# A change to a kernel

A Trainium2 kernel in raw Bass. Each change is traced through the code before it is run; then its result is given, and at the end why.

## The inputs

From the reference program:

~~~python
kernel_name = 'mk_xattn_ffn_d4_seqx_r8_c27f85'
~~~

The reference program's inputs, by name, type and shape:

~~~text
x: float32 [4, 512, 128]
ctx_768: float32 [4, 77, 96]
mask_BxS2_bf1: bool [4, 77]
L0_xattn_Wq: float32 [128, 1024]
L0_xattn_Wk: float32 [96, 1024]
L0_xattn_Wv: float32 [96, 1024]
L0_xattn_Wo: float32 [1024, 128]
L0_xattn_bo: float32 [128]
L0_ffn_gate_w: float32 [8, 128]
L0_ffn_w1: float32 [8, 128, 128]
L0_ffn_w2: float32 [8, 128, 128]
L0_ffn_w3: float32 [8, 128, 128]
L0_ffn_sw1: float32 [128, 128]
L0_ffn_sw2: float32 [128, 128]
L0_ffn_sw3: float32 [128, 128]
L0_ffn_expert_bias: float32 [8]
L1_xattn_Wq: float32 [128, 1024]
L1_xattn_Wk: float32 [96, 1024]
L1_xattn_Wv: float32 [96, 1024]
L1_xattn_Wo: float32 [1024, 128]
L1_xattn_bo: float32 [128]
L1_ffn_Wr: float32 [128, 8]
L1_ffn_norm_w: float32 [8, 128]
L1_ffn_Wg: float32 [8, 128, 256]
L1_ffn_Wu: float32 [8, 128, 256]
L1_ffn_Wd: float32 [8, 256, 128]
L1_ffn_f_norm: float32 [128]
L1_ffn_fWg: float32 [128, 64]
L1_ffn_fWu: float32 [128, 64]
L1_ffn_fWd: float32 [64, 128]
L2_xattn_g_norm: float32 [128]
L2_xattn_null_kv: float32 [2, 64]
L2_xattn_Wq: float32 [128, 1024]
L2_xattn_Wkv: float32 [96, 2048]
L2_xattn_Wout: float32 [1024, 128]
L2_xattn_g_out: float32 [128]
L2_ffn_gate_w: float32 [8, 128]
L2_ffn_lb_bias: float32 [8]
L2_ffn_expert_gate_w: float32 [8, 64, 128]
L2_ffn_expert_up_w: float32 [8, 64, 128]
L2_ffn_expert_down_w: float32 [8, 128, 64]
L2_ffn_shared_gate_w: float32 [128, 128]
L2_ffn_shared_up_w: float32 [128, 128]
L2_ffn_shared_down_w: float32 [128, 128]
L3_xattn_wq: float32 [128, 128]
L3_xattn_bq: float32 [128]
L3_xattn_wk: float32 [128, 96]
L3_xattn_bk: float32 [128]
L3_xattn_wv: float32 [128, 96]
L3_xattn_bv: float32 [128]
L3_xattn_wo: float32 [128, 128]
L3_xattn_bo: float32 [128]
L3_ffn_ln_gamma: float32 [128]
L3_ffn_ln_beta: float32 [128]
L3_ffn_router_w: float32 [8, 128]
L3_ffn_w12: float32 [8, 1024, 128]
L3_ffn_w3: float32 [8, 128, 512]
~~~

## The kernel

This version passes the check below. Parts that the changes do not touch are left out, as marked.

~~~python
from contextlib import ExitStack
import numpy as np
import concourse.bass as bass
from concourse import mybir
# ... lines 5 to 10 stand in the diff
P = 128
B, S, D, CD, NK = 4, 512, 128, 96, 77
T = B * S // P
TPB = S // P
E = 8
NTOK = B * S
# ... lines 17 to 24 stand in the diff
PER = [2, 1, 2, 16]
CHUNKS = [8, 8, 8, 1]
HALVES = [2, 1, 2, 2]
# ... lines 28 to 31 left out
KMAX = NK + 1
UNIT0 = [T * sum(HALVES[:l]) for l in range(4)]
PADV = 128
# ... lines 35 to 62 stand in the diff
        def sem(name):
            return ctx.enter_context(nc.semaphore(name))
        X = sb("X", [P, T, D])
        XTA = sb("XTA", [P, NTOK])
        AW = sb("AW", [P, 4096])
        G = sb("G", [P, B * 16 * KMAX])
        VW = sb("VW", [P, B, 10, D])
# ... lines 70 to 76 stand in the diff
        MK = sb("MK", [1, B * KMAX], U8)
        MB = sb("MB", [1, B, 8, KMAX], BF16)
# ... lines 79 to 82 left out
        ST = sb("ST", [P, T, 6])
        SM = sb("SM", [P, 16, T])
# ... lines 85 to 87 left out
        PR = sb("PR", [P, 4, 8 * KMAX])
# ... lines 89 to 97 left out
        GS = sb("GS", [P, 2, 512])
        HS = sb("HS", [P, 2, 512])
        RT = sb("RT", [P, 12, T, E])
        RC = sb("RC", [P, 2, 24, E])
        W9 = sb("W9", [P, T, EB])
        S9 = sb("S9", [P, T, EB])
        W2 = sb("W2", [P, 4, E])
        PS = ctx.enter_context(nc.psum_tensor("PS", [P, 8, 512], F32))
        ident = CN[:, C_ID:C_ID + P]
        ones = CN[:, C_ONE:C_ONE + P]
        before = CN[:, C_TRI:C_TRI + P]
        iota = CN[:, C_IOTA:C_IOTA + T * E].rearrange("p (t e) -> p t e", e=E)
# ... lines 110 to 115 stand in the diff
        zeroed, mask_made, nh_made = sem("zeroed"), sem("mask_made"), sem("nh_made")
        stats_done, var_ready, pow_ready, rstd_ready = sem("stats_done"), sem("var_ready"), sem("pow_ready"), sem("rstd_ready")
        p_mm, p_ev, vb_ready = sem("p_mm"), sem("p_ev"), sem("vb_ready")
        vb_zero, null_in, gk_done = sem("vb_zero"), sem("null_in"), sem("gk_done")
        xn_ready, xt_ready, xtb_ready = sem("xn_ready"), sem("xt_ready"), sem("xtb_ready")
        q_ready, qtb_ready = sem("q_ready"), sem("qtb_ready")
        score_ready, max_ready, sub_ready, exp_ready = sem("score_ready"), sem("max_ready"), sem("sub_ready"), sem("exp_ready")
# ... lines 123 to 128 stand in the diff
        e_up, e_act, e_mul, e_down, e_acc = sem("e_up"), sem("e_act"), sem("e_mul"), sem("e_down"), sem("e_acc")
        t_in, t_up, t_act, t_mul, t_tr, t_ev, t_out, t_upd = (sem(n) for n in (
            "t_in", "t_up", "t_act", "t_mul", "t_tr", "t_ev", "t_out", "t_upd"))
        xres_done = sem("xres_done")
# ... lines 133 to 138 left out
        def wait(eng, s, v):
            if isinstance(v, int) and v <= 0:
                return
            eng.wait_ge(s, v)
# ... lines 143 to 153 left out
        def in_groups(eng, l, body):
# ... lines 155 to 157 left out
            with eng.Fori(peel, T // n - 1) as i:
                for k in range(n):
# ... lines 160 to 165 stand in the diff
            return (ph - n) % GROUP[l]
        def last(t):
# ... lines 168 to 170 left out
        def windows(l, r, m):
            wide = PER[l] * KEYS[l]
# ... lines 173 to 179 left out
        PREP0 = [sum(sum(prep_counts(m)) for m in range(l)) for l in range(5)]
        @block.sync
        def _(sp):
            sp.dma_start(CT[:, :], ctxT).then_inc(const_in, 16)
            sp.dma_start(CN[:, :], consts).then_inc(const_in, 16)
            sp.dma_start(BO[:, :], rows).then_inc(const_in, 16)
            sp.dma_start(MK[:, :], mask).then_inc(const_in, 16)
# ... lines 187 to 206 stand in the diff
        @block.tensor
        def _(pe):
            mm = nc.tensor.matmul
            def prep(l, between):
                k, g, v, vw = prep_counts(l)
                n0 = PREP0[l]
# ... lines 213 to 255 left out
            def attention(l):
# ... lines 257 to 350 left out
                for t in range(T - lag, T):
                    for hf in range(H):
                        transpose_p(t, t % GROUP[l], hf, lambda: pe.wait_ge(xtb_ready, t0 + T))
# ... lines 354 to 360 stand in the diff
                    for t in range(b * TPB, (b + 1) * TPB):
                        op = mm(PS[:, 3, t * E:(t + 1) * E], XTA[:, t * P:(t + 1) * P], fbuf[:, 0:E], start=True, stop=True)
                    op.then_inc(f_gate, 1)
                for b in range(B):
                    pe.wait_ge(f_xn, T * l + (b + 1) * TPB)
# ... lines 366 to 384 left out
            def experts0():
                pe.wait_ge(p_ev, PREP0[2])
                pe.wait_ge(r_done, 1)
                def up(t, par, g):
                    n = t * 3 + g
                    if g == 0:
                        pe.wait_ge(t_in, t + 1)
                    wait(pe, t_mul, n - 1)
                    q = (par * 3 + g) % 2
                    mm(PS[:, 2 * q, 0:384], XTB[:, par, :], FA[:, F0["up"] + g * 768:F0["up"] + g * 768 + 384], start=True, stop=True)
                    mm(PS[:, 2 * q + 1, 0:384], XTB[:, par, :], FA[:, F0["up"] + g * 768 + 384:F0["up"] + g * 768 + 768],
                       start=True, stop=True).then_inc(t_up, 1)
                def turn(t, par, g):
                    n = t * 3 + g
                    q = (par * 3 + g) % 2
                    pe.wait_ge(t_mul, n + 1)
                    wait(pe, t_ev, n)
                    for k in range(3):
                        op = mm(PS[:, 4, k * P:(k + 1) * P], HS[:, q, k * P:(k + 1) * P], ident, is_transpose=True, start=True, stop=True)
                    op.then_inc(t_tr, 1)
                def down(t, par, g):
                    n = t * 3 + g
                    if g == 0:
                            wait_from(pe, stats_done, 2 * T, t - 1)
                    pe.wait_ge(t_ev, n + 1)
                    for k in range(3):
                        e = g * 3 + k
                        op = mm(PS[:, 6 + par, 0:D], PT[:, k, :], FA[:, F0["down"] + e * P:F0["down"] + (e + 1) * P],
                                start=(e == 0), stop=(e == EB - 1))
                    if g == 2:
                        op.then_inc(t_out, 1)
                def before_by_two(t, par, g):
                    return (t, par, 0) if g == 2 else (t - 1, 1 - par, g + 1)
                def body(t, par):
                    for g in range(3):
                        late = not (isinstance(t, int) and t == 0 and g < 2)
                        if late:
                            turn(*before_by_two(t, par, g))
                        up(t, par, g)
                        if late:
                            down(*before_by_two(t, par, g))
                in_pairs(pe, body)
                for g in (1, 2):
                    turn(T - 1, 1, g)
                    down(T - 1, 1, g)
            def experts(l):
# ... lines 431 to 465 stand in the diff
                        if n:
                            down(b, n - 1)
# ... lines 468 to 473 stand in the diff
                front(l)
                if l < 3:
                    prep(l + 1, lambda: router(l))
                else:
# ... lines 478 to 485 stand in the diff
            def prep(l):
                k, g, v, vw = prep_counts(l)
                slot = [PREP0[l]]
                def bank():
                    slot[0] += 1
                    act.wait_ge(p_mm, slot[0])
# ... lines 492 to 568 left out
            def front(l):
                if l == 3:
                    act.wait_ge(fw_in[3], 16)
                for b in range(B):
# ... lines 573 to 580 stand in the diff
                if l == 0:
                    act.wait_ge(f_gate, B)
                    A(RT[:, 0, :, :], PS[:, 3, 0:T * E].rearrange("p (t e) -> p t e", e=E), ACT.Exp, scale=-1.0).then_inc(r_exp, 1)
# ... lines 584 to 589 left out
            def experts0():
                def gate(t, par, g):
                    n = t * 3 + g
                    q = (par * 3 + g) % 2
                    act.wait_ge(t_up, n + 1)
                    wait(act, t_mul, n - 1)
                    for k in range(3):
                        op = A(GS[:, q, k * P:(k + 1) * P], PS[:, 2 * q, k * P:(k + 1) * P], ACT.Silu,
                               scale=S9[:, t, g * 3 + k:g * 3 + k + 1])
                    op.then_inc(t_act, 1)
# ... lines 600 to 604 left out
                def body(t, par):
                    for g in range(3):
                        if not (isinstance(t, int) and t == 0 and g < 2):
                            ev(*((t, par, 0) if g == 2 else (t - 1, 1 - par, g + 1)))
                        gate(t, par, g)
                in_pairs(act, body)
# ... lines 611 to 627 stand in the diff
            prep(0)
            for l in range(4):
# ... lines 630 to 632 left out
                if l < 3:
# ... lines 634 to 641 stand in the diff
            def powers(l, stage):
# ... lines 643 to 646 left out
            def prep(l):
# ... lines 648 to 651 left out
                if l == 2:
                    pool.wait_ge(vb_ready, B * 2)
                    g.tensor_copy(KV[:, :, B * NK:B * NK + 1], null_k.unsqueeze(1).to_broadcast([P, 8, 1])).then_inc(null_in, 1)
                    pool.wait_ge(null_in, 1)
                    for hh in range(2):
                        r = 64 * hh
                        c = PADV + hh * KEYS[2]
                        g.tensor_copy(VB[r:r + 64, :, c:c + 1], CN[r:r + 64, C_COL + 2:C_COL + 3].unsqueeze(1).to_broadcast([64, 8, 1])).then_inc(null_in, 1)
# ... lines 660 to 670 stand in the diff
                def normalise(t, ph, hf):
                    u = t * H + hf
# ... lines 673 to 675 left out
                    g.tensor_tensor(p, p, RI[:, q, :].unsqueeze(2).to_broadcast([P, 8, KEYS[l]]), ALU.mult).then_inc(prob_ready, 1)
# ... lines 677 to 679 left out
                def body(t, ph):
                    if l == 2 and not (isinstance(t, int) and t <= lag):
                        o_pow(t - lag - 1, (ph + 1) % 2)
                    for hf in range(H):
                        normalise(t, ph, hf)
# ... lines 685 to 688 left out
            def experts0():
                def body(t, par):
                    wait(pool, t_up, 3 * (t - 1))
                    src = XTA[:, at(t * P, P)]
# ... lines 693 to 698 stand in the diff
            prep(0)
            for l in range(4):
# ... lines 701 to 703 left out
                if l < 3:
# ... lines 705 to 710 stand in the diff
            links = [0]
            def link(op):
                links[0] += 1
                op.then_inc(r_chain, 1)
                dve.wait_ge(r_chain, links[0])
            def tt(o, a, b_, op):
                return v.tensor_tensor(o, a, b_, op)
            def ts(o, a, s1, s2, op0, op1=None):
                return v.tensor_scalar(o, a, s1, s2, op0, op1) if op1 is not None else v.tensor_scalar(o, a, s1, s2, op0)
# ... lines 720 to 742 left out
            def stats(t):
                v.bn_stats(ST[:, t, :], X[:, t, :]).then_inc(stats_done, 1)
# ... lines 745 to 852 left out
            def wide(a):
                return a.unsqueeze(2).to_broadcast([P, T, E])
            def top2(src):
                for k, (val, oh) in enumerate(((13, 1), (14, 2))):
# ... lines 857 to 861 left out
                    if k == 0:
                        link(v.scalar_tensor_tensor(out=RT[:, 4, :, :], in0=RT[:, 1, :, :], scalar=-3e38, in1=src, op0=ALU.mult, op1=ALU.add))
                        src = RT[:, 4, :, :]
            def places():
# ... lines 866 to 872 left out
                for step in (1, 2, 4, 8):
# ... lines 874 to 879 stand in the diff
                dve.wait_ge(f_gate, B * (l + 1))
                dve.wait_ge(fw_in[l], 16)
# ... lines 882 to 892 left out
                if l == 1:
                    link(tt(RT[:, 0, :, :], z, wide(SM[:, 11, :]), ALU.mult))
                    link(v.tensor_reduce(SM[:, 1, :], RT[:, 0, :, :], AX.X, ALU.max))
                    v.tensor_tensor(RT[:, 0, :, :], RT[:, 0, :, :], wide(SM[:, 1, :]), ALU.subtract).then_inc(r_logit, 1)
                    dve.wait_ge(r_exp, 2)
                    link(v.tensor_reduce(SM[:, 1, :], RT[:, 0, :, :], AX.X, ALU.add))
                    link(v.reciprocal(SM[:, 2, :], SM[:, 1, :]))
# ... lines 900 to 913 stand in the diff
                    link(ts(SM[:, 2, :], SM[:, 5, :], 1.0, None, ALU.add))
                    v.tensor_copy(SM[:, 3, :], SM[:, 1, :]).then_inc(r_done, 1)
                if l == 2:
                    v.tensor_tensor(RT[:, 0, :, :], z, FA[:, F2["bias"]:F2["bias"] + T * E].rearrange("p (t e) -> p t e", e=E), ALU.add).then_inc(r_logit, 1)
# ... lines 918 to 937 left out
                if l == 3:
# ... lines 939 to 942 left out
                    link(ts(SM[:, 1, :], SM[:, 12, :], 1.0, 1e-12, ALU.add, ALU.add))
# ... lines 944 to 954 stand in the diff
                    v.tensor_scalar(X[:, t, :], X[:, t, :], SM[:, 2, at(t, 1)], SM[:, 1, at(t, 1)],
                                    ALU.mult, ALU.subtract).then_inc(xres_done, 1)
                dve.wait_ge(xres_done, T)
            def experts0():
                dve.wait_ge(r_done, 1)
# ... lines 960 to 969 left out
                def update(t, par):
                    dve.wait_ge(t_out, t + 1)
                    v.tensor_tensor(X[:, t, :], X[:, t, :], PS[:, 6 + par, 0:D], ALU.add).then_inc(t_upd, 1)
                    dve.wait_ge(t_upd, t + 1)
                    stats(t)
                def body(t, par):
                    for g in range(3):
                        if g == 2 and not (isinstance(t, int) and t == 0):
                            update(t - 1, 1 - par)
                        gated(t, par, g)
                in_pairs(dve, body)
                update(T - 1, 1)
            def experts(l):
                plan = PLANS[l]
                n0, q0 = UP0[l], DOWN0[l]
# ... lines 985 to 1014 stand in the diff
            for h in range(8):
# ... lines 1016 to 1021 left out
            for l in range(4):
# ... lines 1023 to 1028 left out
                    prep(l + 1)
                if l == 1:
# ... lines 1031 to 1038 stand in the diff
    a = {k: np.asarray(v) for k, v in inputs.items()}
    def cols(w):
        o = np.zeros((P, w.shape[1]), w.dtype)
        o[:w.shape[0]] = w
        return o
    def chunks(w):
        return w.reshape(-1, P, w.shape[1]).transpose(1, 0, 2).reshape(P, -1)
# ... lines 1046 to 1050 left out
    aw = [
        attention_weights(a["L0_xattn_Wq"], a["L0_xattn_Wk"], a["L0_xattn_Wv"], a["L0_xattn_Wo"]),
        attention_weights(a["L1_xattn_Wq"], a["L1_xattn_Wk"], a["L1_xattn_Wv"], a["L1_xattn_Wo"]),
        attention_weights(a["L2_xattn_Wq"], l2k, l2v, a["L2_xattn_Wout"]),
        np.concatenate([cols(a["L3_xattn_wk"].T), cols(a["L3_xattn_wv"].T), a["L3_xattn_wq"].T, a["L3_xattn_wo"].T], 1),
    ]
# ... lines 1057 to 1059 left out
    up = np.stack([w1.reshape(P, 3, 384), w3.reshape(P, 3, 384)], 2).reshape(P, -1)
    fw0 = [a["L0_ffn_gate_w"].T, everywhere(np.tile(a["L0_ffn_expert_bias"], T)), up, w2.reshape(P, -1)]
# ... lines 1062 to 1079 stand in the diff
    consts = np.concatenate([
        np.eye(P, dtype=f), np.ones((P, P), f), (i[:, None] < i[None, :]).astype(f),
# ... lines 1082 to 1088 stand in the diff
    data = {"x": a["x"].reshape(NTOK, D), "ctxT": a["ctx_768"].reshape(B * NK, CD).T, "mask": mask,
# ... lines 1090 to 1095 stand in the diff
        v = np.ascontiguousarray(v)
# ... lines 1097 to 1103 stand in the diff
~~~

## The check

Each version is built for the chip and then run in the instruction-level simulator with its race detector on. The run must end, and the outputs must be finite and agree with the reference within bounds. A version can fail by a data race, a semaphore race, a deadlock, NaN or inf, wrong values, a read of memory that it has not written, or a refusal by the build. The simulator fills memory that was never written with NaN and refuses most reads of bytes that still belong to an earlier tile. The race detector takes semaphore waits and drains, with what follows from them, as order. Queue order serves between TensorE's matmuls and transposes, except in the row-tile case below; on another engine it does not order a compute instruction's write after an earlier compute instruction's read, whatever the distance. It also counts as data races, when nothing orders them, two engines on one PSUM bank and 32-partition quadrant, reads included; two matmuls from different row tiles of one tiling mode into one bank and quadrant; and two Pool instructions in which different Q7 cores both read or both write the same 16 partitions, the cores being counted from each operand's start partition. A wait on an engine's compute instruction covers its earlier compute instructions. Most reads of SBUF or PSUM bytes last written under another tensor's name are refused, padding included.

## Change 1, to the kernel above

~~~diff
--- before.py
+++ after.py
@@ -5,6 +5,7 @@
 F32 = mybir.dt.float32
 BF16 = mybir.dt.bfloat16
 U8 = mybir.dt.uint8
+I32 = mybir.dt.int32
 ALU = mybir.AluOpType
 ACT = mybir.ActivationFunctionType
 AX = mybir.AxisListType
@@ -17,8 +18,7 @@
 LN_EPS = 1e-5
 RMS_EPS = 1e-6
 NEG = -3.3e38
-CAP1 = 512
-CAP3 = 640
+CAP = {1: 512, 3: 640}
 CLAMP = 10000.0
 HEADS = [16, 8, 16, 16]
 KEYS = [NK, NK, NK + 1, NK]
@@ -35,28 +35,35 @@
 EB = E + 1
 F0 = dict(gate=0, bias=8, up=136, down=136 + EB * 256)
 F0["end"] = F0["down"] + EB * 128
-F1 = dict(gate=0, norm=8, g=17, u=17 + 17 * 128, down=17 + 34 * 128)
-F1["end"] = F1["down"] + 17 * 128
+F1 = dict(gate=0, norm=8, g=17, u=17 + 128, down=17 + 2 * 128)
+F1["end"] = F1["down"] + 128
 F2 = dict(gate=0, bias=8, g=136, u=136 + 5 * 128, down=136 + 10 * 128)
 F2["end"] = F2["down"] + 5 * 128
-F3 = dict(gate=0, gamma=8, beta=9, g=10, u=10 + 32 * 128, down=10 + 64 * 128)
-F3["end"] = F3["down"] + 32 * 128
+F3 = dict(gate=0, gamma=8, beta=9, end=10)
 FA_COLS = max(F0["end"], F2["end"])
-FB_COLS = max(F1["end"], F3["end"])
 C_ID, C_ONE, C_TRI, C_IOTA, C_BM, C_GO = 0, 128, 256, 384, 512, 528
 C_COL = 528 + 128
-C_END = C_COL + 6
+C_SPARE = C_COL + 6
+C_END = C_SPARE + 2 * T
 PLANS = {
-    1: [(2 * e + c, P, [(e, 0, P, c == 0, c == 1)]) for e in range(E) for c in range(2)] + [(2 * E, P, [(E, 0, P, True, True)])],
-    2: [(c, P, [(2 * c, 0, 64, True, True), (2 * c + 1, 64, P, True, True)]) for c in range(4)] + [(4, P, [(E, 0, P, True, True)])],
-    3: [(4 * e + c, P, [(e, 0, P, c == 0, c == 3)]) for e in range(E) for c in range(4)],
+    1: [(0, [(E, 0, 0, P)])],
+    2: [(c, [(2 * c, 2 * c, 0, 64), (2 * c + 1, 2 * c + 1, 64, P)]) for c in range(4)] + [(4, [(E, E, 0, P)])],
 }
-SUMS = {1: EB, 2: EB, 3: E}
-UP0 = {1: 0, 2: B * len(PLANS[1]), 3: B * (len(PLANS[1]) + len(PLANS[2]))}
-DOWN0 = {1: 0, 2: B * SUMS[1], 3: B * (SUMS[1] + SUMS[2])}
+SUMS = {1: 1, 2: EB}
+HID = {1: 2, 3: 4}
+GROUPS = {1: [4], 3: [3, 2]}
+SLOT_TILES = {l: CAP[l] // P for l in (1, 3)}
+STEPS = {l: HID[l] * len(GROUPS[l]) for l in (1, 3)}
+WCOLS = {l: 3 * HID[l] * P for l in (1, 3)}
+SPARE = 2 * NTOK
+ROUND = {1: 0, 3: 1}
+UP0 = {1: 0, 2: B + E * STEPS[1]}
+SLOT0 = {1: B, 3: B + E * STEPS[1] + B * len(PLANS[2])}
+DOWN0 = {1: 0, 2: B}
+GROUP0 = {1: 0, 3: E * len(GROUPS[1])}
 POWS = [1, 1, 1, 2, 2, 1, 1, 2]
 POW0 = [sum(POWS[:s]) for s in range(8)]
-def fused_decoder_kernel(nc, x, ctxT, mask, consts, rows, aw, fw, out):
+def fused_decoder_kernel(nc, x, ctxT, mask, consts, rows, aw, fw, ew, slots, made, out):
     with ExitStack() as ctx:
         def sb(name, shape, dt=F32):
             return ctx.enter_context(nc.sbuf_tensor(name, shape, dt))
@@ -70,7 +77,15 @@
         KV = sb("KV", [P, 8, B * NK + 1])
         VB = sb("VB", [P, 8, 2 * PADV + 2 * KMAX])
         FA = sb("FA", [P, FA_COLS])
-        FB = sb("FB", [P, FB_COLS])
+        FB = sb("FB", [P, F1["end"]])
+        FC = sb("FC", [P, F3["end"]])
+        WS = sb("WS", [P, 2, WCOLS[3]])
+        XS = sb("XS", [P, 2, SLOT_TILES[3], D])
+        XTS = sb("XTS", [P, 2, CAP[3]])
+        YS = sb("YS", [P, 2, 4, D])
+        YG = sb("YG", [P, 2 * T, D])
+        RK = sb("RK", [P, 4, 2, T])
+        IX = sb("IX", [P, 2, 2 * T], I32)
         CT = sb("CT", [CD, B * NK])
         CN = sb("CN", [P, C_END])
         BO = sb("BO", [1, 3 * 128])
@@ -110,6 +125,8 @@
         headmask = CN[:, C_BM:C_BM + 16]
         g_out = CN[:, C_GO:C_GO + P]
         g_norm, null_k, null_v, bq, bk, bv = (CN[:, C_COL + i:C_COL + i + 1] for i in range(6))
+        spare = CN[:, C_SPARE:C_SPARE + 2 * T].rearrange("p (k t) -> p k t", k=2)
+        gamma, beta = (FC[:, F3[n]:F3[n] + 1] for n in ("gamma", "beta"))
         x_in, const_in, stored = sem("x_in"), sem("const_in"), sem("stored")
         aw_in = [sem(f"aw_in{l}") for l in range(4)]
         fw_in = [sem(f"fw_in{l}") for l in range(4)]
@@ -123,6 +140,11 @@
         sum_ready, inv_ready, prob_ready = sem("sum_ready"), sem("inv_ready"), sem("prob_ready")
         pt_ready, pte_ready, out_ready, upd_done = sem("pt_ready"), sem("pte_ready"), sem("out_ready"), sem("upd_done")
         o_chain, o_eps, o_rstd = sem("o_chain"), sem("o_eps"), sem("o_rstd")
+        zero_made, slots_clear, r_idx, scattered = sem("zero_made"), sem("slots_clear"), sem("r_idx"), sem("scattered")
+        ws_in, xs_in, y_out = ([sem(f"{n}{k}") for k in range(2)] for n in ("ws_in", "xs_in", "y_out"))
+        xs_turned, xts_ready, y_made, ys_ready = sem("xs_turned"), sem("xts_ready"), sem("y_made"), sem("ys_ready")
+        gathered = [sem(f"gathered{b}") for b in range(B)]
+        x_acc = sem("x_acc")
         f_xn, f_xt, f_xta, f_gate = sem("f_xn"), sem("f_xt"), sem("f_xta"), sem("f_gate")
         r_chain, r_logit, r_exp, r_count, r_sums, r_done, wn_done = (
             sem("r_chain"), sem("r_logit"), sem("r_exp"), sem("r_count"), sem("r_sums"), sem("r_done"), sem("wn_done"))
@@ -160,6 +182,15 @@
                     body(n * i + k, k)
             for t in range(T - n, T):
                 body(t, t % n)
+        def in_expert_pairs(eng, body):
+            body(0)
+            with eng.Fori(1, E // 2 - 1) as i:
+                body(2 * i)
+            body(E - 2)
+        def turn_at(l):
+            return max(1, STEPS[l] - 2)
+        def steps_of(l):
+            return [(g, n, sum(GROUPS[l][:g]), c) for g, n in enumerate(GROUPS[l]) for c in range(HID[l])]
         def at(start, n):
             return slice(start, start + n) if isinstance(start, int) else bass.ds(start, n)
         def before_by(l, ph, n):
@@ -187,20 +218,51 @@
             sp.dma_start(AW[:, :], aw[0]).then_inc(aw_in[0], 16)
             sp.dma_start(X[:, :, :], x.rearrange("(t p) d -> p t d", p=P)).then_inc(x_in, 16)
             sp.dma_start(FA[:, 0:F0["end"]], fw[0]).then_inc(fw_in[0], 16)
-            sp.dma_start(FB[:, 0:F1["end"]], fw[1]).then_inc(fw_in[1], 16)
-            for l in range(1, 4):
+            sp.dma_start(FB[:, :], fw[1]).then_inc(fw_in[1], 16)
+            sp.dma_start(FC[:, :], fw[3]).then_inc(fw_in[3], 16)
+            sp.wait_ge(zero_made, 1)
+            for l in (1, 3):
+                sp.dma_start(slots[l].rearrange("(p n) d -> p n d", p=P),
+                             YS[:, 0, 0, :].unsqueeze(1).to_broadcast([P, (E * CAP[l] + SPARE) // P, D])).then_inc(slots_clear, 16)
+            def expert_weights(l, e, k):
+                n = WCOLS[l]
+                sp.dma_start(WS[:, k, 0:n], ew[l].rearrange("(e p) n -> p e n", p=P)[:, e, :]).then_inc(ws_in[k], 16)
+            def expert_slots(l, e, k):
+                n = SLOT_TILES[l]
+                sp.dma_start(XS[:, k, 0:n, :].rearrange("p j d -> p (j d)"),
+                             slots[l][0:E * CAP[l], :].rearrange("(e p j) d -> p e (j d)", p=P, j=n)[:, e, :]).then_inc(xs_in[k], 16)
+            def sparse_experts(l):
+                G = len(GROUPS[l])
+                g0 = GROUP0[l]
+                for k in range(2):
+                    expert_weights(l, k, k)
+                sp.wait_ge(scattered, 16 * 2 * T * (ROUND[l] + 1))
+                for k in range(2):
+                    expert_slots(l, k, k)
+                def pair(e0):
+                    more = not (isinstance(e0, int) and e0 == E - 2)
+                    for k in range(2):
+                        e = e0 + k
+                        for g, n in enumerate(GROUPS[l]):
+                            q, before = (k * G + g) % 2, sum(GROUPS[l][:g])
+                            sp.wait_ge(ys_ready, g0 + e * G + g + 1)
+                            sp.dma_start(made[l].rearrange("(e p j) d -> p e (j d)", p=P, j=SLOT_TILES[l])[:, e, before * D:(before + n) * D],
+                                         YS[:, q, 0:n, :].rearrange("p j d -> p (j d)")).then_inc(y_out[q], 16)
+                        if more:
+                            expert_weights(l, e + 2, k)
+                            expert_slots(l, e + 2, k)
+                in_expert_pairs(sp, pair)
+            for l in (1, 2):
                 sp.wait_ge(p_mm, PREP0[l])
-                n = 4096 if l < 3 else 512
-                sp.dma_start(AW[:, 0:n], aw[l]).then_inc(aw_in[l], 16)
-                if l >= 2:
-                    if l == 2:
-                        sp.wait_ge(t_upd, T)
-                    else:
-                        sp.wait_ge(e_acc, DOWN0[2])
-                    dst = FA if l == 2 else FB
-                    sp.dma_start(dst[:, 0:(F2 if l == 2 else F3)["end"]], fw[l]).then_inc(fw_in[l], 16)
-            with sp.Fori(0, B) as b:
-                sp.wait_ge(e_acc, DOWN0[3] + (b + 1) * SUMS[3])
+                sp.dma_start(AW[:, :], aw[l]).then_inc(aw_in[l], 16)
+            sp.wait_ge(t_upd, T)
+            sp.dma_start(FA[:, 0:F2["end"]], fw[2]).then_inc(fw_in[2], 16)
+            sparse_experts(1)
+            sp.wait_ge(p_mm, PREP0[3])
+            sp.dma_start(AW[:, 0:512], aw[3]).then_inc(aw_in[3], 16)
+            sparse_experts(3)
+            for b in range(B):
+                sp.wait_ge(x_acc, 2 * T + 2 * TPB * (b + 1))
                 sp.dma_start(out.rearrange("(b t p) d -> p b t d", p=P, t=TPB)[:, b, :, :],
                              X[:, :, :].rearrange("p (b t) d -> p b t d", t=TPB)[:, b, :, :]).then_inc(stored, 16)
             sp.wait_ge(stored, 16 * B)
@@ -354,7 +416,7 @@
                         project(t, t % GROUP[l], hf)
             def front(l):
                 pe.wait_ge(fw_in[l], 16)
-                fbuf = FA if l % 2 == 0 else FB
+                fbuf = {1: FB, 3: FC}.get(l, FA)
                 xn = PR[:, :, :].rearrange("p i n -> p (i n)")
                 def gates(b):
                     pe.wait_ge(f_xta, B * l + b + 1)
@@ -431,35 +493,32 @@
                 plan = PLANS[l]
                 n0, q0 = UP0[l], DOWN0[l]
                 N, Q = len(plan), SUMS[l]
-                fbuf = FA if l == 2 else FB
-                fo = {1: F1, 2: F2, 3: F3}[l]
+                fbuf, fo = (FA, F2) if l == 2 else (FB, F1)
                 pe.wait_ge(f_xta, B * (l + 1))
                 pe.wait_ge(r_done, l + 1)
                 if l == 1:
-                    pe.wait_ge(wn_done, 2 * EB)
+                    pe.wait_ge(wn_done, 2)
                 def up(b, n):
-                    c, m, _ = plan[n]
+                    c = plan[n][0]
                     k = n0 + b * N + n
                     if n >= 2:
                         pe.wait_ge(e_mul, k - 1)
                     rhs = XTA[:, bass.ds(b * S, S)]
                     bkp = n % 2
-                    mm(PS[0:m, bkp, :], fbuf[:, fo["g"] + c * P:fo["g"] + c * P + m], rhs, start=True, stop=True)
-                    mm(PS[0:m, 2 + bkp, :], fbuf[:, fo["u"] + c * P:fo["u"] + c * P + m], rhs, start=True, stop=True).then_inc(e_up, 1)
+                    mm(PS[:, bkp, :], fbuf[:, fo["g"] + c * P:fo["g"] + (c + 1) * P], rhs, start=True, stop=True)
+                    mm(PS[:, 2 + bkp, :], fbuf[:, fo["u"] + c * P:fo["u"] + (c + 1) * P], rhs, start=True, stop=True).then_inc(e_up, 1)
                 def down(b, n):
-                    c, m, downs = plan[n]
+                    c, downs = plan[n]
                     k = n0 + b * N + n
                     pe.wait_ge(e_mul, k + 1)
-                    for e, lo, hi, start, stop in downs:
-                        q = q0 + b * Q + e
-                        if start and e >= 2:
-                            pe.wait_ge(e_acc, q - 1)
+                    for e, o, lo, hi in downs:
+                        if o >= 2:
+                            pe.wait_ge(e_acc, q0 + b * Q + o - 1)
                         for j in range(TPB):
-                            op = mm(PS[:, 4 + e % 2, j * P:(j + 1) * P], HS[lo:hi, n % 2, j * P:(j + 1) * P],
+                            op = mm(PS[:, 4 + o % 2, j * P:(j + 1) * P], HS[lo:hi, n % 2, j * P:(j + 1) * P],
                                     fbuf[lo:hi, fo["down"] + c * P:fo["down"] + (c + 1) * P],
-                                    start=(start and j == 0), stop=stop, skip_group_check=True)
-                        if stop:
-                            op.then_inc(e_down, 1)
+                                    start=(j == 0), stop=True, skip_group_check=True)
+                        op.then_inc(e_down, 1)
                 with pe.Fori(0, B) as b:
                     for n in range(N):
                         up(b, n)
@@ -468,6 +527,55 @@
                     down(b, N - 1)
                     pe.wait_ge(e_mul, n0 + (b + 1) * N)
                     pe.wait_ge(e_acc, q0 + (b + 1) * Q)
+            def sparse_experts(l):
+                G, N, H = len(GROUPS[l]), STEPS[l], HID[l]
+                steps, r = steps_of(l), ROUND[l]
+                n0, g0 = SLOT0[l], GROUP0[l]
+                pe.wait_ge(r_done, l + 1)
+                def turn(e, k):
+                    pe.wait_ge(xs_in[k], 16 * (E // 2 * r + (e - k) // 2 + 1) if isinstance(e, int) else 8 * (e - k) + 16 * (E // 2 * r + 1))
+                    wait(pe, xts_ready, E * r + e)
+                    for g, n in enumerate(GROUPS[l]):
+                        for j in range(n):
+                            op = mm(PS[:, 6 + (g if G == 2 else k), j * P:(j + 1) * P], XS[:, k, sum(GROUPS[l][:g]) + j, :], ident,
+                                    is_transpose=True, start=True, stop=True)
+                    op.then_inc(xs_turned, 1)
+                def up(e, k, n):
+                    g, tiles, before, c = steps[n]
+                    q = (k * N + n) % 2
+                    if n == 0:
+                        pe.wait_ge(xts_ready, E * r + e + 1)
+                        pe.wait_ge(ws_in[k], 16 * (E // 2 * r + (e - k) // 2 + 1) if isinstance(e, int) else 8 * (e - k) + 16 * (E // 2 * r + 1))
+                    wait(pe, e_mul, n0 + e * N + n - 1)
+                    rhs = XTS[:, k, before * P:(before + tiles) * P]
+                    mm(PS[:, q, 0:tiles * P], WS[:, k, c * P:(c + 1) * P], rhs, start=True, stop=True)
+                    mm(PS[:, 2 + q, 0:tiles * P], WS[:, k, (H + c) * P:(H + c + 1) * P], rhs, start=True, stop=True).then_inc(e_up, 1)
+                def down(e, k, n):
+                    g, tiles, before, c = steps[n]
+                    q = (k * N + n) % 2
+                    pe.wait_ge(e_mul, n0 + e * N + n + 1)
+                    if c == 0:
+                        wait(pe, ys_ready, g0 + e * G + g - 1)
+                    for j in range(tiles):
+                        op = mm(PS[:, 4 + (k * G + g) % 2, j * P:(j + 1) * P], HS[:, q, j * P:(j + 1) * P],
+                                WS[:, k, (2 * H + c) * P:(2 * H + c + 1) * P],
+                                start=(c == 0 and j == 0), stop=(c == H - 1), skip_group_check=True)
+                    if c == H - 1:
+                        op.then_inc(y_made, 1)
+                def pair(e0):
+                    more = not (isinstance(e0, int) and e0 == E - 2)
+                    for k in range(2):
+                        for n in range(N):
+                            up(e0 + k, k, n)
+                            if n == turn_at(l) and (k == 0 or more):
+                                turn(e0 + k + 1, 1 - k)
+                            if n:
+                                down(e0 + k, k, n - 1)
+                            elif k:
+                                down(e0, 0, N - 1)
+                    down(e0 + 1, 1, N - 1)
+                turn(0, 0)
+                in_expert_pairs(pe, pair)
             prep(0, lambda: None)
             for l in range(4):
                 attention(l)
@@ -478,8 +586,10 @@
                     router(l)
                 if l == 0:
                     experts0()
-                else:
+                if l in (1, 2):
                     experts(l)
+                if l in (1, 3):
+                    sparse_experts(l)
         @block.scalar
         def _(act):
             A = nc.scalar.activation
@@ -573,8 +683,7 @@
                     act.wait_ge(f_xt, B * l + b + 1)
                     dst = XTA[:, b * S:(b + 1) * S]
                     if l == 3:
-                        A(dst, PS[:, 4 + b % 2, :], ACT.Identity, bias=FB[:, F3["beta"]:F3["beta"] + 1],
-                          scale=FB[:, F3["gamma"]:F3["gamma"] + 1]).then_inc(f_xta, 1)
+                        A(dst, PS[:, 4 + b % 2, :], ACT.Identity, bias=beta, scale=gamma).then_inc(f_xta, 1)
                     else:
                         A(dst, PS[:, 4 + b % 2, :], ACT.Copy).then_inc(f_xta, 1)
             def router(l):
@@ -611,17 +720,64 @@
                 ev(T - 1, 1, 1)
                 ev(T - 1, 1, 2)
             def experts(l):
-                plan, n0 = PLANS[l], UP0[l]
-                N = len(plan)
+                n0, N = UP0[l], len(PLANS[l])
                 func = ACT.Gelu if l == 1 else ACT.Silu
                 with act.Fori(0, B) as b:
                     for n in range(N):
-                        m = plan[n][1]
                         act.wait_ge(e_up, n0 + b * N + n + 1)
                         if n >= 2:
                             act.wait_ge(e_mul, n0 + b * N + n - 1)
-                        A(GS[0:m, n % 2, :], PS[0:m, n % 2, :], func).then_inc(e_act, 1)
+                        A(GS[:, n % 2, :], PS[:, n % 2, :], func).then_inc(e_act, 1)
                     act.wait_ge(e_mul, n0 + (b + 1) * N)
+            def sparse_experts(l):
+                G, N = len(GROUPS[l]), STEPS[l]
+                steps, r = steps_of(l), ROUND[l]
+                n0, g0 = SLOT0[l], GROUP0[l]
+                def turned(e, k):
+                    act.wait_ge(xs_turned, E * r + e + 1)
+                    wait(act, e_up, n0 + (e - 1) * N)
+                    for g, tiles in enumerate(GROUPS[l]):
+                        before = sum(GROUPS[l][:g])
+                        dst = XTS[:, k, before * P:(before + tiles) * P]
+                        src = PS[:, 6 + (g if G == 2 else k), 0:tiles * P]
+                        if l == 1:
+                            op = A(dst, src, ACT.Copy, scale=FB[:, at(F1["norm"] + e, 1)])
+                        else:
+                            op = A(dst, src, ACT.Identity, bias=beta, scale=gamma)
+                    op.then_inc(xts_ready, 1)
+                def gate(e, k, n):
+                    tiles, q = steps[n][1], (k * N + n) % 2
+                    act.wait_ge(e_up, n0 + e * N + n + 1)
+                    wait(act, e_mul, n0 + e * N + n - 1)
+                    A(GS[:, q, 0:tiles * P], PS[:, q, 0:tiles * P], ACT.Gelu if l == 1 else ACT.Silu).then_inc(e_act, 1)
+                def output(e0, k, n):
+                    g, tiles, before, c = steps[n]
+                    if c < HID[l] - 1:
+                        return
+                    q = (k * G + g) % 2
+                    act.wait_ge(y_made, g0 + (e0 + k) * G + g + 1)
+                    if l == 1:
+                        if not isinstance(e0, int):
+                            act.wait_ge(y_out[q], 8 * e0)
+                        else:
+                            wait(act, y_out[q], 16 * (e0 // 2))
+                    else:
+                        act.wait_ge(y_out[q], 16 * (E // 2 + k) + 16 * e0)
+                    A(YS[:, q, 0:tiles, :], PS[:, 4 + q, 0:tiles * P].rearrange("p (j d) -> p j d", d=D), ACT.Copy).then_inc(ys_ready, 1)
+                def pair(e0):
+                    more = not (isinstance(e0, int) and e0 == E - 2)
+                    for k in range(2):
+                        for n in range(N):
+                            gate(e0 + k, k, n)
+                            if n == turn_at(l) and (k == 0 or more):
+                                turned(e0 + k + 1, 1 - k)
+                            if n:
+                                output(e0, k, n - 1)
+                            elif k:
+                                output(e0, 0, N - 1)
+                    output(e0, 1, N - 1)
+                turned(0, 0)
+                in_expert_pairs(act, pair)
             act.wait_ge(const_in, 64)
             A(gcol[:, 0:1], g_norm, ACT.Copy, scale=float(SCALE[2])).then_inc(zeroed, 1)
             act.wait_ge(zeroed, 1)
@@ -634,8 +790,10 @@
                     prep(l + 1)
                 if l == 0:
                     experts0()
-                else:
+                if l in (1, 2):
                     experts(l)
+                if l in (1, 3):
+                    sparse_experts(l)
         @block.gpsimd
         def _(pool):
             g = nc.gpsimd
@@ -660,11 +818,9 @@
                         pool.wait_ge(null_in, 2 + hh)
                 if l == 1:
                     pool.wait_ge(fw_in[1], 16)
-                    for e in range(EB):
-                        n = 2 * P if e < E else P // 2
-                        for o in (F1["g"], F1["u"]):
-                            w = FB[:, o + e * 2 * P:o + e * 2 * P + n]
-                            g.tensor_scalar(w, w, FB[:, F1["norm"] + e:F1["norm"] + e + 1], None, ALU.mult).then_inc(wn_done, 1)
+                    for o in (F1["g"], F1["u"]):
+                        w = FB[:, o:o + P]
+                        g.tensor_scalar(w, w, FB[:, F1["norm"] + E:F1["norm"] + EB], None, ALU.mult).then_inc(wn_done, 1)
             def attention(l):
                 H, lag = HALVES[l], LAG[l]
                 u0 = UNIT0[l]
@@ -693,6 +849,24 @@
                     g.tensor_copy(XTB[:, par, :], src).then_inc(t_in, 1)
                 pool.wait_ge(f_xta, B)
                 in_pairs(pool, body)
+            def scatter(l):
+                xn = PR[:, :, :].rearrange("p i n -> p (i n)")
+                pool.wait_ge(slots_clear, 32)
+                pool.wait_ge(r_idx, ROUND[l] + 1)
+                for t in range(T):
+                    for k in range(2):
+                        i = k * T + t
+                        g.indirect_dma_start(slots[l], bass.IndirectOffsetOnAxis(ap=IX[:, 0, i:i + 1], axis=0),
+                                             xn[:, t * P:(t + 1) * P], None).then_inc(scattered, 16)
+            def gather(l):
+                for q in range(2):
+                    pool.wait_ge(y_out[q], 16 * (E // 2 if l == 1 else E // 2 + E))
+                for t in range(T):
+                    for k in range(2):
+                        i = k * T + t
+                        g.indirect_dma_start(YG[:, i, :], None, made[l], bass.IndirectOffsetOnAxis(ap=IX[:, 1, i:i + 1], axis=0)
+                                             ).then_inc(gathered[t // TPB], 16)
+            g.memset(YS[:, :, :, :], 0.0).then_inc(zero_made, 1)
             g.memset(NH[:, :], -0.5).then_inc(nh_made, 1)
             pool.wait_ge(nh_made, 1)
             pool.wait_ge(const_in, 64)
@@ -705,6 +879,9 @@
                     prep(l + 1)
                 if l == 0:
                     experts0()
+                if l in (1, 3):
+                    scatter(l)
+                    gather(l)
         @block.vector
         def _(dve):
             v = nc.vector
@@ -874,6 +1051,21 @@
                     link(tt(RC[:, 1 - a, 8:24, :], RC[:, a, 8:24, :], RC[:, a, 8 - step:24 - step, :], ALU.add))
                     a = 1 - a
                 link(tt(RT[:, 7, :, :], PS[:, 0, 0:T * E].rearrange("p (t e) -> p t e", e=E), RC[:, a, 7:23, :], ALU.add))
+            def slot_rows(l):
+                cap = float(CAP[l])
+                link(ts(RT[:, 8, :, :], RT[:, 7, :, :], cap, None, ALU.is_lt))
+                link(v.scalar_tensor_tensor(out=RT[:, 9, :, :], in0=iota, scalar=cap, in1=RT[:, 7, :, :], op0=ALU.mult, op1=ALU.add))
+                for k in range(2):
+                    link(tt(RT[:, 3, :, :], RT[:, 1 + k, :, :], RT[:, 8, :, :], ALU.mult))
+                    link(v.tensor_reduce(RK[:, 0, k, :], RT[:, 3, :, :], AX.X, ALU.add))
+                    link(tt(RT[:, 3, :, :], RT[:, 3, :, :], RT[:, 9, :, :], ALU.mult))
+                    link(v.tensor_reduce(RK[:, 1, k, :], RT[:, 3, :, :], AX.X, ALU.add))
+                link(ts(RK[:, 2, :, :], RK[:, 0, :, :], -1.0, 1.0, ALU.mult, ALU.add))
+                link(v.scalar_tensor_tensor(out=RK[:, 2, :, :], in0=spare, scalar=float(E * CAP[l]), in1=RK[:, 2, :, :],
+                                            op0=ALU.add, op1=ALU.mult))
+                link(tt(RK[:, 2, :, :], RK[:, 2, :, :], RK[:, 1, :, :], ALU.add))
+                link(v.tensor_copy(IX[:, 0, :], RK[:, 2, :, :].rearrange("p k t -> p (k t)")))
+                v.tensor_copy(IX[:, 1, :], RK[:, 1, :, :].rearrange("p k t -> p (k t)")).then_inc(r_idx, 1)
             counts = [0]
             def router(l):
                 z = PS[:, 3, 0:T * E].rearrange("p (t e) -> p t e", e=E)
@@ -900,14 +1092,12 @@
                     link(tt(RT[:, 6, :, :], RT[:, 0, :, :], wide(SM[:, 2, :]), ALU.mult))
                     top2(RT[:, 6, :, :])
                     places()
-                    link(ts(RT[:, 8, :, :], RT[:, 7, :, :], float(CAP1), None, ALU.is_ge))
-                    link(tt(RT[:, 8, :, :], RT[:, 8, :, :], RT[:, 5, :, :], ALU.mult))
-                    link(v.tensor_reduce(SM[:, 3, :], RT[:, 8, :, :], AX.X, ALU.max))
-                    link(ts(SM[:, 4, :], SM[:, 3, :], -1.0, 1.0, ALU.mult, ALU.add))
-                    link(tt(RT[:, 6, :, :], RT[:, 6, :, :], RT[:, 5, :, :], ALU.mult))
-                    link(tt(W9[:, :, 0:E], RT[:, 6, :, :], wide(SM[:, 4, :]), ALU.mult))
-                    link(v.tensor_copy(W9[:, :, E], SM[:, 3, :]))
-                    link(v.tensor_reduce(SM[:, 5, :], W9[:, :, 0:E], AX.X, ALU.add))
+                    slot_rows(1)
+                    link(tt(SM[:, 4, :], RK[:, 0, 0, :], RK[:, 0, 1, :], ALU.mult))
+                    link(tt(RK[:, 3, 0, :], SM[:, 13, :], SM[:, 4, :], ALU.mult))
+                    link(tt(RK[:, 3, 1, :], SM[:, 14, :], SM[:, 4, :], ALU.mult))
+                    link(ts(W9[:, :, E], SM[:, 4, :], -1.0, 1.0, ALU.mult, ALU.add))
+                    link(tt(SM[:, 5, :], RK[:, 3, 0, :], RK[:, 3, 1, :], ALU.add))
                     link(ts(SM[:, 5, :], SM[:, 5, :], 1.0, None, ALU.add))
                     link(tt(SM[:, 5, :], SM[:, 5, :], SM[:, 8, :], ALU.mult))
                     link(tt(SM[:, 1, :], SM[:, 0, :], SM[:, 5, :], ALU.mult))
@@ -944,11 +1134,9 @@
                     link(v.reciprocal(SM[:, 2, :], SM[:, 1, :]))
                     link(tt(SM[:, 3, :], SM[:, 12, :], SM[:, 2, :], ALU.mult))
                     places()
-                    link(ts(RT[:, 8, :, :], RT[:, 7, :, :], float(CAP3), None, ALU.is_lt))
-                    link(tt(RT[:, 1, :, :], RT[:, 1, :, :], wide(SM[:, 2, :]), ALU.mult))
-                    link(tt(RT[:, 2, :, :], RT[:, 2, :, :], wide(SM[:, 3, :]), ALU.mult))
-                    link(tt(RT[:, 1, :, :], RT[:, 1, :, :], RT[:, 2, :, :], ALU.add))
-                    v.tensor_tensor(W9[:, :, 0:E], RT[:, 1, :, :], RT[:, 8, :, :], ALU.mult).then_inc(r_done, 1)
+                    slot_rows(3)
+                    link(tt(RK[:, 3, 0, :], SM[:, 2, :], RK[:, 0, 0, :], ALU.mult))
+                    v.tensor_tensor(RK[:, 3, 1, :], SM[:, 3, :], RK[:, 0, 1, :], ALU.mult).then_inc(r_done, 1)
             def residual():
                 dve.wait_ge(r_done, 2)
                 with dve.Fori(0, T) as t:
@@ -985,30 +1173,47 @@
                 N, Q = len(plan), SUMS[l]
                 dve.wait_ge(r_done, l + 1)
                 def gated(b, n):
-                    m = plan[n][1]
                     dve.wait_ge(e_act, n0 + b * N + n + 1)
-                    v.tensor_tensor(HS[0:m, n % 2, :], PS[0:m, 2 + n % 2, :], GS[0:m, n % 2, :], ALU.mult).then_inc(e_mul, 1)
-                def weigh(b, e, n_e):
-                    dve.wait_ge(e_down, q0 + b * Q + e + 1)
+                    v.tensor_tensor(HS[:, n % 2, :], PS[:, 2 + n % 2, :], GS[:, n % 2, :], ALU.mult).then_inc(e_mul, 1)
+                def weigh(b, e, o):
+                    dve.wait_ge(e_down, q0 + b * Q + o + 1)
                     for j in range(TPB):
                         t = b * TPB + j
-                        op = v.scalar_tensor_tensor(out=X[:, t, :], in0=PS[:, 4 + e % 2, j * P:(j + 1) * P],
+                        op = v.scalar_tensor_tensor(out=X[:, t, :], in0=PS[:, 4 + o % 2, j * P:(j + 1) * P],
                                                     scalar=W9[:, t, e:e + 1], in1=X[:, t, :], op0=ALU.mult, op1=ALU.add)
                     op.then_inc(e_acc, 1)
-                    dve.wait_ge(e_acc, q0 + b * Q + e + 1)
+                    dve.wait_ge(e_acc, q0 + b * Q + o + 1)
                 with dve.Fori(0, B) as b:
                     for n in range(N):
                         gated(b, n)
                         if n:
-                            for e, lo, hi, start, stop in plan[n - 1][2]:
-                                if stop:
-                                    weigh(b, e, n)
-                    for e, lo, hi, start, stop in plan[N - 1][2]:
-                        if stop:
-                            weigh(b, e, N)
-                    if l < 3:
+                            for e, o, lo, hi in plan[n - 1][1]:
+                                weigh(b, e, o)
+                    for e, o, lo, hi in plan[N - 1][1]:
+                        weigh(b, e, o)
+                    if l == 2:
                         for j in range(TPB):
                             stats(b * TPB + j)
+            def sparse_experts(l):
+                N, steps, n0 = STEPS[l], steps_of(l), SLOT0[l]
+                def pair(e0):
+                    for k in range(2):
+                        for n in range(N):
+                            cols, q = steps[n][1] * P, (k * N + n) % 2
+                            dve.wait_ge(e_act, n0 + (e0 + k) * N + n + 1)
+                            v.tensor_tensor(HS[:, q, 0:cols], PS[:, 2 + q, 0:cols], GS[:, q, 0:cols], ALU.mult).then_inc(e_mul, 1)
+                in_expert_pairs(dve, pair)
+                a0 = 2 * T * ROUND[l]
+                for b in range(B):
+                    dve.wait_ge(gathered[b], 16 * 2 * TPB * (ROUND[l] + 1))
+                    for k in range(2):
+                        for t in range(b * TPB, (b + 1) * TPB):
+                            v.scalar_tensor_tensor(out=X[:, t, :], in0=YG[:, k * T + t, :], scalar=RK[:, 3, k, t:t + 1],
+                                                   in1=X[:, t, :], op0=ALU.mult, op1=ALU.add).then_inc(x_acc, 1)
+                        dve.wait_ge(x_acc, a0 + (2 * b + k + 1) * TPB)
+                    if l == 1:
+                        for t in range(b * TPB, (b + 1) * TPB):
+                            stats(t)
             dve.wait_ge(const_in, 64)
             v.memset(ONEB[:, :], 1.0)
             link(ts(MKF[:, :], MK[:, :], -NEG, NEG, ALU.mult, ALU.add))
@@ -1031,8 +1236,10 @@
                     residual()
                 if l == 0:
                     experts0()
-                else:
+                if l in (1, 2):
                     experts(l)
+                if l in (1, 3):
+                    sparse_experts(l)
 def kernel(**inputs):
     import concourse.bacc as bacc
     from concourse.bass_utils import run_bass_kernel_spmd
@@ -1062,18 +1269,18 @@
     def padded(w):
         return np.concatenate([w, np.zeros((P, P - w.shape[1]), w.dtype)], 1)
     fw1 = [a["L1_ffn_Wr"], a["L1_ffn_norm_w"].T, a["L1_ffn_f_norm"][:, None],
-           a["L1_ffn_Wg"].transpose(1, 0, 2).reshape(P, -1), padded(a["L1_ffn_fWg"]),
-           a["L1_ffn_Wu"].transpose(1, 0, 2).reshape(P, -1), padded(a["L1_ffn_fWu"]),
-           chunks(a["L1_ffn_Wd"].reshape(-1, D)), cols(a["L1_ffn_fWd"])]
+           padded(a["L1_ffn_fWg"]), padded(a["L1_ffn_fWu"]), cols(a["L1_ffn_fWd"])]
     fw2 = [a["L2_ffn_gate_w"].T, everywhere(np.tile(a["L2_ffn_lb_bias"], T)),
            a["L2_ffn_expert_gate_w"].transpose(2, 0, 1).reshape(P, -1), a["L2_ffn_shared_gate_w"].T,
            a["L2_ffn_expert_up_w"].transpose(2, 0, 1).reshape(P, -1), a["L2_ffn_shared_up_w"].T,
            chunks(a["L2_ffn_expert_down_w"].transpose(0, 2, 1).reshape(-1, D)), a["L2_ffn_shared_down_w"].T]
-    w12 = a["L3_ffn_w12"].transpose(2, 0, 1)
-    fw3 = [a["L3_ffn_router_w"].T, a["L3_ffn_ln_gamma"][:, None], a["L3_ffn_ln_beta"][:, None],
-           w12[:, :, :512].reshape(P, -1), w12[:, :, 512:].reshape(P, -1),
-           chunks(a["L3_ffn_w3"].transpose(0, 2, 1).reshape(-1, D))]
+    fw3 = [a["L3_ffn_router_w"].T, a["L3_ffn_ln_gamma"][:, None], a["L3_ffn_ln_beta"][:, None]]
     fw = [np.concatenate(f, 1) for f in (fw0, fw1, fw2, fw3)]
+    def expert_weights(gate_up, down):
+        d = down.reshape(E, -1, P, D).transpose(0, 2, 1, 3).reshape(E, P, -1)
+        return np.concatenate([gate_up, d], 2).reshape(E * P, -1)
+    ew = {1: expert_weights(np.concatenate([a["L1_ffn_Wg"], a["L1_ffn_Wu"]], 2), a["L1_ffn_Wd"]),
+          3: expert_weights(a["L3_ffn_w12"].transpose(0, 2, 1), a["L3_ffn_w3"].transpose(0, 2, 1))}
     i = np.arange(P)
     f = np.float32
     null = a["L2_xattn_null_kv"]
@@ -1082,7 +1289,8 @@
         np.broadcast_to(np.tile(np.arange(E, dtype=f), T), (P, P)),
         (i[:, None] // 8 == np.arange(16)[None, :]).astype(f), everywhere(a["L2_xattn_g_out"]),
         a["L2_xattn_g_norm"][:, None], np.concatenate([null[0], null[0]])[:, None], np.concatenate([null[1], null[1]])[:, None],
-        a["L3_xattn_bq"][:, None], a["L3_xattn_bk"][:, None], a["L3_xattn_bv"][:, None]], 1)
+        a["L3_xattn_bq"][:, None], a["L3_xattn_bk"][:, None], a["L3_xattn_bv"][:, None],
+        (i[:, None] + P * np.arange(2 * T)[None, :]).astype(f)], 1)
     rows = np.concatenate([a["L0_xattn_bo"], a["L1_xattn_bo"], a["L3_xattn_bo"]])[None]
     m = a["mask_BxS2_bf1"]
     mask = np.concatenate([np.ones((B, 1), m.dtype), m], 1).reshape(1, -1).view(np.uint8)
@@ -1090,6 +1298,7 @@
             "consts": consts, "rows": rows}
     data.update({f"aw{l}": w for l, w in enumerate(aw)})
     data.update({f"fw{l}": w for l, w in enumerate(fw)})
+    data.update({f"ew{l}": w for l, w in ew.items()})
     nc = bacc.Bacc("TRN2", target_bir_lowering=False, num_devices=1)
     arrays, aps = {}, {}
     for name, v in data.items():
@@ -1097,7 +1306,9 @@
         arrays[f"in_{name}"] = v
         aps[name] = nc.dram_tensor(f"in_{name}", v.shape, mybir.dt.from_np(v.dtype), kind="ExternalInput").ap()
     out = nc.dram_tensor("out", (NTOK, D), F32, kind="ExternalOutput").ap()
+    slots = {l: nc.dram_tensor(f"slots{l}", (E * CAP[l] + SPARE, D), F32).ap() for l in (1, 3)}
+    made = {l: nc.dram_tensor(f"made{l}", (E * CAP[l], D), F32).ap() for l in (1, 3)}
     fused_decoder_kernel(nc, aps["x"], aps["ctxT"], aps["mask"], aps["consts"], aps["rows"],
-                         [aps[f"aw{l}"] for l in range(4)], [aps[f"fw{l}"] for l in range(4)], out)
+                         [aps[f"aw{l}"] for l in range(4)], [aps[f"fw{l}"] for l in range(4)], {l: aps[f"ew{l}"] for l in ew}, slots, made, out)
     r = run_bass_kernel_spmd(nc, [arrays], core_ids=[0])
     return r.results[0]["out"].reshape(B, S, D)
~~~

### Trace

1. Hunks in order.
 - Constants: `CAP`, `F1`, `F3`, `PLANS`, `SUMS`, `STEPS`, `SLOT0`, `DOWN0`, `GROUP0`; `C_SPARE` adds 32 columns to CN.
 - SBUF: FB shrinks; FC, WS, XS, XTS, YS, YG, RK, IX are new.
 - New semaphores from `zero_made` to `x_acc`; helpers `in_expert_pairs`, `turn_at`, `steps_of`.
 - SP: clears `slots`, streams weights and slots, stores `made`, loads AW/FA in a new order, stores out by `x_acc`.
 - PE: `experts` simplified; `sparse_experts` on banks 0-7.
 - ACT: `turned`, `gate`, `output`. Pool: memset of YS, two scaling ops, `scatter`, `gather`.
 - DVE: `slot_rows`, new weights, `sparse_experts`. Host: `fw1`, `fw3`, `ew`, spare columns, DRAM `slots` and `made`.

2. Shapes. F1 ends at 17+3·128=401; the host gives 8+8+1+128·3=401. F3 is 8+1+1=10. WCOLS is 768 and 1536; `ew[1]` has 256+256+256 columns, `ew[3]` 1024+512. Down weights become `(E, P, chunk, D)`, matching `WS[:, k, (2 * H + c) * P:...]`. CN gains `i + P * arange(32)`, which fills `C_END`. SBUF: FB was 12298 columns (49192 B). The replacement is 1604+40+12288+5120+5120+4096+16384+512+256+128=45548 B, so space shrinks.

3. Slot indices. `RT[:, 9]` is e·cap+place; times one-hot times kept, summed, it gives `RK[:, 1, k]`, or 0 when dropped. The scatter row is that, or E·CAP+spare, unique over p, k and t, up to E·CAP+4095; the tensor has E·CAP+4096 rows. A dropped gather reads row 0 with weight 0, and row 0 is stored. Could two scatters name one row? A token's two experts differ and places count earlier tokens, so no overlap appears. The body of `places` is partly omitted, but the old capacity test already rests on it.

4. Weights. Layer 1 formerly zeroed both weights upon any overflow and gave the shared expert the overflow flag. Now SM4 = kept0·kept1, weights val·SM4, shared 1−SM4: the same. Layer 3 gives SM2 and SM3 times their own kept flags, as before. Layer 1 applies the norm weight as the scale in `turned` instead of in the weights; layer 3 applies gamma and beta there. Equal, given that the source xn in PR is what XTA transposes.

5. Row layout. XS reads row e·CAP+p·n+j into [p, j]; `turn` puts tile j in columns j·P; `down` returns partition p; `made` stores (j d) from `before*D`. For layer 3, groups 3+2 give columns 0:384 and 384:640. These agree.

6. Zero fill. `g.memset(YS...)` precedes `zero_made`; SP waits it and broadcasts `YS[:, 0, 0, :]`. `pool.wait_ge(slots_clear, 32)` covers both clears before the scatter. Does ACT overwrite YS[0] while a clear reads it? Output for expert 0 follows y_made, xs_in and scattered, all after `slots_clear`. Closed.

7. Shared DMA counts. The Trainium skill's DMA page warns that two DMAs in flight on one semaphore can fill each other's threshold. `scattered` is waited only at 512 and 1024, the totals; `gathered[b]` only at 128 and 256. `ws_in[k]` and `xs_in[k]`: expert e+2 is issued only after `ys_ready` for e, which follows PE's waits for e. `turn(2, 0)` asks 32, in the loop e=4 gives 8·4+16=48, e=7 k=1 gives 64; round 3 begins at 80. `y_out`: layer 1 expert e0+k waits 16·(e0/2), so one is in flight; layer 3 waits 16·(4+e), again one. Gather asks 64 and 192 = 16·(4+8). Exact.

8. PE pipeline, layer 1: n0=4, N=2. Expert 0: up 0, up 1, turn(1,1), down 0; expert 1: up 0, down(0,0,1), up 1, turn(2,0), down 0; then down 1. turn(2,0) needs XS[0] reloaded, which needs ys_ready 1; ACT issues `output(e0, 0, N - 1)` at k=1, n=0, before `turned(2,0)`. No cycle. Middle pair e0=4 repeats this; the last pair skips turn(8). Layer 3: `turn_at` is 6 and the same output again comes at n=0 of k=1. No cycle there either.

9. Banks and buffers. Up on bank q waits `e_mul` through step s−2, whose product came after its `e_act`, so banks q and 2+q are evacuated. Bank 4+q waits `ys_ready` two groups back. Banks 6/7 wait `xts_ready` for e−1. HS[q] is rewritten after up(s), issued after down(s−2), and the check lets a wait cover earlier PE work. XTS[k] waits `e_up` through expert e−2; round 3 starts at 40−8=32, past round 1's end of 20. Start flags clear only at c=0, j=0; later tiles find clear bits and overwrite, as the skill's PSUM page describes.

10. Transitions. Banks 6/7 might still be read by prep(2) evacuation when turn(0,0) runs: PE waited `e_mul` at the end of `experts(1)`, following ACT and DVE work past prep. In layer 3, `r_done` and `f_xta` stand before. `SLOT0[3]`=4+16+20=40 and DOWN0[2]=4 match the increments. `experts(1)` uses only o=0 and drains `e_acc` each block.

11. SP order. Could the delayed aw[3] or fw[2] starve PE? aw[1] and aw[2] come first, fw[2] after `t_upd`, all before layer 1's slots; prep(3) runs in layer 2, after them. FC is loaded at start. No stall.

12. X, PR, IX. Each k-block ends with `dve.wait_ge(x_acc, a0 + (2 * b + k + 1) * TPB)`, so the second add sees the first, and stats the second. SP stores at 32+8(b+1). PR is reused only after DVE saw `gathered`, which follows `scattered`. IX is rewritten in round 3 after the same wait. RK[3] reaches DVE's read through r_done, PE and ACT's e_act. `stats` moved from experts to sparse for layer 1, the counts unchanged.

13. Legality. Transposes are fp32 SBUF into PSUM; Pool touches SBUF and DMA only; the indirect DMAs issue from Pool. `made` rows are fully stored before gathering; `slots` rows fully cleared before XS. A per-partition AP as scale with Copy is the least-supported operand, with no line against it.

14. Weighing. No fault was found. The riskiest new access is the unordered run of 32 indirect scatters into `slots`; disjoint rows from `spare` and places, with SP's full `scattered` wait, close it. The forecast is a pass, with residual doubt over conservative treatment of indirect writes.

Verdict before the run: it passes the check (chance of passing: 77 in 100).

### Result

The version passed the check.

## Why change 1 passed

A near version failed with a data race:

~~~text
RaceCondition: Single-core race (core 0)
WRITE(slots1) without proper synchronization with prior op WRITE(slots1) that updates scattered to 352, but this WRITE only waited on scattered >= 0. Both are SDMA packets (numbered per (queue, engine) ring, over the whole run, in the order their producers registered them): prior is packet #21 on SWDGE queue 0 (qPoolDynamic) engine 0; current is packet #22 on SWDGE queue 0 (qPoolDynamic) engine 0: same ring (engine 0), but no packet from #21 up to (not including) #22 carries DMB or WB, and a bit on the later packet itself orders nothing before it. Remedy: DMB or WB on the earlier packet (or on [cut]
[cut]
~~~

From that version to this one:

~~~diff
--- before.py
+++ after.py
@@ -44,5 +44,6 @@
 C_ID, C_ONE, C_TRI, C_IOTA, C_BM, C_GO = 0, 128, 256, 384, 512, 528
 C_COL = 528 + 128
-C_END = C_COL + 8
+C_SPARE = C_COL + 6
+C_END = C_SPARE + 2 * T
 PLANS = {
     1: [(0, [(E, 0, 0, P)])],
@@ -55,5 +56,5 @@
 STEPS = {l: HID[l] * len(GROUPS[l]) for l in (1, 3)}
 WCOLS = {l: 3 * HID[l] * P for l in (1, 3)}
-SPARE = P
+SPARE = 2 * NTOK
 ROUND = {1: 0, 3: 1}
 UP0 = {1: 0, 2: B + E * STEPS[1]}
@@ -124,5 +125,6 @@
         headmask = CN[:, C_BM:C_BM + 16]
         g_out = CN[:, C_GO:C_GO + P]
-        g_norm, null_k, null_v, bq, bk, bv, spare1, spare3 = (CN[:, C_COL + i:C_COL + i + 1] for i in range(8))
+        g_norm, null_k, null_v, bq, bk, bv = (CN[:, C_COL + i:C_COL + i + 1] for i in range(6))
+        spare = CN[:, C_SPARE:C_SPARE + 2 * T].rearrange("p (k t) -> p k t", k=2)
         gamma, beta = (FC[:, F3[n]:F3[n] + 1] for n in ("gamma", "beta"))
         x_in, const_in, stored = sem("x_in"), sem("const_in"), sem("stored")
@@ -1060,5 +1062,6 @@
                     link(v.tensor_reduce(RK[:, 1, k, :], RT[:, 3, :, :], AX.X, ALU.add))
                 link(ts(RK[:, 2, :, :], RK[:, 0, :, :], -1.0, 1.0, ALU.mult, ALU.add))
-                link(ts(RK[:, 2, :, :], RK[:, 2, :, :], spare1 if l == 1 else spare3, None, ALU.mult))
+                link(v.scalar_tensor_tensor(out=RK[:, 2, :, :], in0=spare, scalar=float(E * CAP[l]), in1=RK[:, 2, :, :],
+                                            op0=ALU.add, op1=ALU.mult))
                 link(tt(RK[:, 2, :, :], RK[:, 2, :, :], RK[:, 1, :, :], ALU.add))
                 link(v.tensor_copy(IX[:, 0, :], RK[:, 2, :, :].rearrange("p k t -> p (k t)")))
@@ -1288,5 +1291,5 @@
         a["L2_xattn_g_norm"][:, None], np.concatenate([null[0], null[0]])[:, None], np.concatenate([null[1], null[1]])[:, None],
         a["L3_xattn_bq"][:, None], a["L3_xattn_bk"][:, None], a["L3_xattn_bv"][:, None],
-        (i + E * CAP[1]).astype(f)[:, None], (i + E * CAP[3]).astype(f)[:, None]], 1)
+        (i[:, None] + P * np.arange(2 * T)[None, :]).astype(f)], 1)
     rows = np.concatenate([a["L0_xattn_bo"], a["L1_xattn_bo"], a["L3_xattn_bo"]])[None]
     m = a["mask_BxS2_bf1"]
~~~

Pool issues 32 indirect scatters a round into `slots[l]` with no wait between them: `scattered` is waited only at 512 and 1024. No two scatters may therefore name one row.

Kept pairs get expert·cap+place. Dropped pairs are the easy place to break. This version gives each its own row: `spare` holds `i + P * arange(2 * T)`, 0 to 4095. `scalar=float(E * CAP[l])` puts these rows behind the slots, and `SPARE = 2 * NTOK` gives 4096 rows to hold them.

In the near version the spare row was only `i + E * CAP[1]` with `SPARE = P`. Every dropped pair on one partition named the same row, in any of the 32 scatters. Its run reports WRITE(slots1) against WRITE(slots1). The prior write takes `scattered` to 352 = 22·16, so it is the 22nd scatter (t=10, k=1). The current packet is the next on that ring, likely from the 23rd. The message does not name the row, but the lines that differ concern only the spare rows.

The Trainium skill's DMA page agrees: two DMAs through one engine are not ordered, and the completion semaphore is the author's order.

On a chip. No chip run of this version is shown, and a pass in the simulator leaves that open.

The trace in hindsight. The forecast was right. Step 3 decided it, with step 14: rows "unique over p, k and t" up to E·CAP+4095 in a tensor of E·CAP+4096 rows, which is what the near version lacked. Step 3 rested on the partly left-out `places`, step 4 on the left-out source of the normalised rows in PR, and step 10 on the left-out evacuation in `prep`. The pass settles for the simulator that kept rows do not collide on this input, that the bank 6/7 handover holds, and that the build takes the per-partition scale with Copy in step 13.

To carry over. When a change scatters rows by several indirect DMAs with no wait between them, check that every row, including those for dropped entries, is unique across all the DMAs in flight, not only within one.
